# A change to a kernel

A Trainium2 kernel in raw Bass. Each change is traced through the code before it is run; then its result is given, and at the end why.

## The inputs

From the reference program:

~~~python
kernel_name = 'mk_prb_d1_jaxref_r4_0bb327'
_drawn_inputs = setup_inputs
def setup_inputs(seed: int=0):
    np.random.seed(seed)
    _w = jnp.asarray
    def _L0_attn_setup():
        import jax, jax.numpy as jnp
        import numpy as np
        H = 16
        SEG = 512
        DIL = 8
        BLOCK_M = 64
        key = jax.random.key(seed)
        k1, k2, k3 = jax.random.split(key, 3)
        B, M, D = (2, 2048, 256)
        x = jax.random.normal(k1, (B, M, D), dtype=jnp.float32)
        Wqkv = jax.random.normal(k2, (3 * D, D), dtype=jnp.float32) * 0.02
        Wout = jax.random.normal(k3, (D, D), dtype=jnp.float32) * 0.02
        return {'x': x, 'Wqkv': Wqkv, 'Wout': Wout}
    _L0_attn_in = _L0_attn_setup()
    def _L0_ffn_setup():
        import jax, jax.numpy as jnp
        import numpy as np
        HIDDEN = 256
        INTER = 1024
        key = jax.random.key(seed)
        k1, k2, k3, k4, k5 = jax.random.split(key, 5)
        hidden_states = jax.random.normal(k1, (4, 512, HIDDEN), dtype=jnp.float32)
        W1 = jax.random.normal(k2, (HIDDEN, INTER), dtype=jnp.float32) * (1.0 / np.sqrt(HIDDEN))
        b1 = jax.random.normal(k3, (INTER,), dtype=jnp.float32) * 0.02
        W2 = jax.random.normal(k4, (INTER, HIDDEN), dtype=jnp.float32) * (1.0 / np.sqrt(INTER))
        b2 = jax.random.normal(k5, (HIDDEN,), dtype=jnp.float32) * 0.02
        return {'hidden_states': hidden_states, 'W1': W1, 'b1': b1, 'W2': W2, 'b2': b2}
    _L0_ffn_in = _L0_ffn_setup()
    _d = {'L0_attn_x': _L0_attn_in['x'], 'L0_attn_Wqkv': _L0_attn_in['Wqkv'], 'L0_attn_Wout': _L0_attn_in['Wout'], 'L0_ffn_W1': _L0_ffn_in['W1'], 'L0_ffn_b1': _L0_ffn_in['b1'], 'L0_ffn_W2': _L0_ffn_in['W2'], 'L0_ffn_b2': _L0_ffn_in['b2']}
    _x0 = _d['L0_attn_x']
    _d['L0_attn_x'] = jax.random.normal(jax.random.fold_in(jax.random.key(seed), 1), (16, 1024, 256), dtype=_x0.dtype)
    del _x0
    return _d
def setup_inputs(seed=0):
    import zlib
    import numpy as np
    out = dict(_drawn_inputs(seed))
    spreads = {}
    factors = {'L0_attn_Wqkv': 5.357, 'L0_attn_Wout': 5.332, 'L0_ffn_b1': 4.93, 'L0_ffn_b2': 3.541}
    for name, (base, spread) in spreads.items():
        noise = np.random.default_rng([zlib.crc32(name.encode()), seed]).standard_normal(out[name].shape)
        drawn = base * np.exp(spread * noise) if base else spread * noise
        out[name] = jnp.asarray(drawn.astype(out[name].dtype))
    for name, factor in factors.items():
        out[name] = (out[name] * factor).astype(out[name].dtype)
    return out
~~~

## The kernel

This version passes the check below. Parts that the changes do not touch are left out, as marked.

~~~python
from contextlib import ExitStack
import concourse.bass as bass
from concourse import mybir
F32 = mybir.dt.float32
F32R = mybir.dt.float32r
ALU = mybir.AluOpType
ACT = mybir.ActivationFunctionType
AX = mybir.AxisListType
P = 128
H = 16
HD = 16
SEG = 512
DIL = 8
BLOCK_M = 64
KEYS = SEG // DIL
T = SEG // P
NB = SEG // BLOCK_M
PB = P // NB
PAIRS = H // 2
PW = 2 * HD
PR = 3 * PW
QUADS = 2
D = H * HD
DH = D // P
EPS = 1e-5
GUARD = 1e-10
def ln_attention_ffn(nc, x, wq_t, wkv_t, wout_t, w1, b1, w2, b2, out):
    NSEG = x.shape[0] * x.shape[1] // SEG
    INTER = w1.shape[1]
    NH = INTER // P
    SCALE = float(HD) ** -0.5
    HBUF = 4
    LAG = 2
    EARLY = 5
    YB = 2
    PAIR_ORDER = [half * (PAIRS // 2) + j for j in range(PAIRS // 2) for half in range(DH)]
    Q_PACKED = 16 * 3
    K_PACKED = 16 * 3
# ... lines 39 to 43 left out
    with ExitStack() as ctx:
        def sb(name, shape, dt):
            return ctx.enter_context(nc.sbuf_tensor(name, shape, dt))
        def sem(name):
            return ctx.enter_context(nc.semaphore(name))
# ... lines 49 to 63 left out
        yt_dram = nc.dram_tensor("yt_dram", [P // PW, PW, P // PW, DH, T, PW], F32).ap()
# ... lines 65 to 71 left out
        xt_dram = nc.dram_tensor("xt_dram", [D // PW, PW, P // PW, P], F32).ap()
# ... lines 73 to 75 left out
        q_part = [sb(f"q_{n}", [P, DH, SEG], F32R) for n in ("hi", "lo")]
        q_pack = sb("q_pack", [P, PAIRS, SEG], F32R)
        kv = sb("kv", [P, 2 * D], F32)
        v = sb("v", [P, 2, PAIRS, PW], F32)
# ... lines 80 to 82 left out
        k_dram = nc.dram_tensor("k_dram", [2, PAIRS // 2, PW, DH * P], F32).ap()
# ... lines 84 to 89 left out
        den_dram = nc.dram_tensor("den_dram", [P // PW, 2, QUADS, SEG], F32).ap()
        rden_dram = nc.dram_tensor("rden_dram", [P // PW, 2, QUADS, SEG], F32).ap()
# ... lines 92 to 104 left out
        def bank(name):
            return ctx.enter_context(nc.psum_tensor(name, [P, SEG], F32))
        misc_banks = ctx.enter_context(nc.psum_tensor("misc", [P, 2, SEG], F32))
        misc = [misc_banks[:, i] for i in range(2)]
        h_bank = [bank(f"h_bank{i}") for i in range(2)]
        s_banks = ctx.enter_context(nc.psum_tensor("s_banks", [P, 2, SEG], F32))
# ... lines 111 to 113 left out
        def key_banks(s):
            return (s_bank[0], s_bank[1]) if isinstance(s, int) and s == -2 else (misc[1], misc[0])
# ... lines 116 to 122 left out
        consts_made = sem("consts_made")
# ... lines 124 to 144 left out
        first_keys_var = sem("first_keys_var")
# ... lines 146 to 170 left out
        k_packed = sem("k_packed")
        pack_zeroed = sem("pack_zeroed")
        v_ready = sem("v_ready")
        k_hi = sem("k_hi")
# ... lines 175 to 193 left out
        h_hi = sem("h_hi")
        h_lo = sem("h_lo")
        h_used = sem("h_used")
        y_psum = sem("y_psum")
# ... lines 198 to 202 left out
        def pair_order(s):
            return (0, 2, 1, 3, 4, 5, 6, 7) if isinstance(s, int) and s == -1 else PAIR_ORDER
        def score_bank(s, n):
            if isinstance(s, int) and s == -1 and n in (2, 3):
                return misc[n % 2]
            return s_bank[n % 2]
        def query_banks(s):
            return y_bank if isinstance(s, int) and s == -2 else h_bank
        def past(count):
            return max(count, 0) if isinstance(count, int) else count
        def iterations(eng, first_step, lead_step, step):
            def fixed(s):
                step(s, s % 2, s >= 0, 0 <= s + 1 < NSEG, s + 2 < NSEG, s + 3 < NSEG)
            first_step()
            lead_step()
            for s in range(2):
                fixed(s)
            with eng.Fori(1, NSEG // 2 - 2) as half:
                step(half * 2, 0, True, True, True, True)
                step(half * 2 + 1, 1, True, True, True, True)
            for s in range(NSEG - 4, NSEG):
                fixed(s)
        def tiles(s, par):
            return T if isinstance(s, int) and s == 0 else T + 1 - par
        def tile_steps(s, ffn):
            if isinstance(s, int) and s == -1:
                return {i: i for i in range(LAG, EARLY)}, {i: i - LAG for i in range(LAG, EARLY)}
            if isinstance(s, int) and s == 0:
                return {LAG + 1: EARLY + LAG}, {LAG + 2 * i: EARLY - LAG + i for i in range(NH - EARLY)}
            if not ffn:
                return {}, {}
            return {i: i for i in range(LAG, NH)}, {i: i - LAG for i in range(LAG, NH)}
        def tail_tiles(s, attention):
            if isinstance(s, int) and s < 0:
                return 0, [(0, 1), (EARLY, EARLY + 1)][s + 2]
            return s + 1, (0, 1) if attention else ()
        def w1_half(tile, half):
            return tile[:, :, half * (INTER // 2):(half + 1) * (INTER // 2)]
        def w2_half(tile, half):
            return tile[:, half * (NH // 2):(half + 1) * (NH // 2)]
        def f32(tile):
            return tile.bitcast(F32)
        def by_tensor(s):
            return isinstance(s, int) and s <= 0
        def later(s):
            return not (isinstance(s, int) and s == 0)
        def key_tiles(s):
            return (4, 6, 7) if isinstance(s, int) and s == 0 else (3, 5, 6)
        def by_rows(s):
            return isinstance(s, int) and s == NSEG - 1
        def block_order(tile):
            return tile.rearrange("p (i t n) -> p t i n", i=P // PW, t=T)
        def token_order(tile):
            return tile.rearrange("p (t i n) -> p t i n", i=P // PW, t=T)
        block = ctx.enter_context(nc.Block())
        @block.sync
        def _(sp):
            def load_x(seg, par):
                sp.dma_start(x_raw[:, par], x_rows[seg]).then_inc(x_loaded[par], 16)
            def load_keys(seg):
                sp.dma_start(x_keys[:], x_key_rows[bass.ds(seg * KEYS, P)]).then_inc(x_keys_loaded, 16)
            def first_step():
                load_keys(0)
                for half, loaded in enumerate((x_first_half, x_loaded[0])):
                    rows = slice(half * (T // 2), (half + 1) * (T // 2))
                    sp.dma_start(x_raw[:, 0, rows], x_rows[0][:, rows]).then_inc(loaded, 16)
                sp.dma_start(wkv_raw, wkv_t.rearrange("(c p) n -> p c n", p=P)).then_inc(wkv_loaded, 16)
                sp.dma_start(wq_raw, wq_t.rearrange("(c p) n -> p c n", p=P)).then_inc(wq_loaded, 16)
                load_x(1, 1)
                sp.dma_start(w1_raw, w1.rearrange("(c p) n -> p c n", p=P)).then_inc(w1_loaded, 16)
                sp.dma_start(w2_raw, w2.rearrange("(c p) n -> p c n", p=P)).then_inc(w2_loaded, 16)
                sp.dma_start(b1_cols[:], b1).then_inc(const_loaded, 16)
                sp.dma_start(b2_rows[:], b2.partition_broadcast(P)).then_inc(const_loaded, 16)
                wout_heads = wout_t.rearrange("(c j a d) n -> c a j d n", c=DH, a=2, d=HD)
                for c in range(DH):
                    for a in range(2):
                        sp.dma_start(wout_raw[a::2, c], wout_heads[c, a]).then_inc(wout_loaded, 16)
            def keys_to_dram(s):
                sp.wait_ge(k_hi, s + 3)
                sp.dma_start(k_dram[0].rearrange("j d n -> (j d) n"),
                             f32(k_part[0][:]).rearrange("p c n -> p (c n)")).then_inc(k_out, 16)
                sp.wait_ge(k_lo, s + 3)
                sp.dma_start(k_dram[1].rearrange("j d n -> (j d) n"),
                             f32(k_part[1][:]).rearrange("p c n -> p (c n)")).then_inc(k_out, 16)
            def pack_keys(s):
                sp.wait_ge(k_out, (s + 2) * 32)
                for r, part in enumerate((0, 0, 1)):
                    sp.dma_start(f32(k_pack[PW * r:PW * (r + 1)]).rearrange("d j c n -> d j (c n)"),
                                 k_dram[part].rearrange("j d n -> d j n")).then_inc(k_packed, 16)
            def pack(s, j):
                if j == 0:
                    sp.wait_ge(q_hi, (s + 3) * DH)
                    sp.wait_ge(q_lo, (s + 3) * DH)
                for r, part in enumerate((0, 1, 0)):
                    sp.dma_start(f32(q_pack[PW * r:PW * (r + 1), j::PAIRS // 2, :]),
                                 f32(q_part[part][PW * j:PW * (j + 1)])).then_inc(pair_packed[j], 16)
            def den_to_dram(s):
                sp.wait_ge(num_den_ready, (s + 1) * QUADS)
                for a in range(2):
                    sp.dma_start(den_dram[:, a], num_den[1 - a::PW, :, a]).then_inc(den_out, 16)
            def den_spread(s):
                sp.wait_ge(den_out, (s + 1) * 32)
                sp.dma_start(den[:], den_dram.rearrange("j a q (c n) -> (j a q c) n", c=P // H)).then_inc(den_in, 16)
                sp.dma_start(num_den[1::2, :, 0], num_den[1::2, :, 1]).then_inc(num_merged, 16)
            def rden_to_dram(s):
                sp.wait_ge(rden_ready, s + 1)
                sp.dma_start(rden_dram.rearrange("j a q (c n) -> (j a q c) n", c=P // H), rden[:]).then_inc(rden_out, 16)
            def rden_spread(s):
                sp.wait_ge(rden_out, (s + 1) * 16)
                for j in range(P // PW):
                    sp.dma_start(rden_rows[PW * j:PW * (j + 1)].rearrange("p q n -> p (q n)"),
                                 rden_dram[j].rearrange("a q n -> a (q n)").unsqueeze(0).to_broadcast([HD, 2, QUADS * SEG])
                                 ).then_inc(rden_rows_in, 16)
            def lead_step():
                sp.wait_ge(xn_ready, 1)
                load_x(2, 0)
                sp.wait_ge(xn_keys_ready, 2)
                load_keys(2)
                keys_to_dram(-1)
                pack_keys(-1)
                pack(-1, 0)
                den_to_dram(0)
                pack(-1, 1)
                den_spread(0)
                pack(-1, 2)
                pack(-1, 3)
            def blocks_to_dram(s):
                sp.wait_ge(z_ready, s)
                for i in range(P // PW):
                    sp.dma_start(xt_dram[:, :, i].rearrange("j c n -> c j n"),
                                 z[PW * i:PW * (i + 1)].rearrange("c j t n -> c j (t n)")).then_inc(xt_out, 16)
            def transposed_in(s):
                sp.wait_ge(xt_out, s * 64)
                sp.dma_start(xt_raw[:], xt_dram.rearrange("(a j) c i n -> (j c) a (i n)", a=DH)).then_inc(xt_in, 16)
            def load_again(s, par):
                sp.wait_ge(y_stored[par], (s - par) * 8)
                sp.dma_start(x_b2[:, par], x_rows[s]).then_inc(x_again[par], 16)
            def y_to_dram(s):
                sp.wait_ge(y_ready, (s + 1) * YB)
                for j in range(P // PW):
                    sp.dma_start(yt_dram[:, :, j].rearrange("i n a t c -> n i (a t c)"),
                                 y_blocks[PW * j:PW * (j + 1)].rearrange("n i a t c -> n i (a t c)")).then_inc(y_out, 16)
            def y_from_dram(s):
                sp.wait_ge(y_out, (s + 1) * 64)
                sp.dma_start(y_mem[:, 1], yt_dram.rearrange("i n j a t c -> (i n) (j a t c)")).then_inc(y_in, 16)
            def store(s, par):
                sp.wait_ge(y_added, (s + 1) * DH)
                sp.dma_start(out_rows[s], x_b2[:, par]).then_inc(y_stored[par], 16)
            def step(s, par, ffn, attention, norm, load):
                if norm and not by_tensor(s):
                    blocks_to_dram(s)
                if ffn:
                    rden_to_dram(s)
                if norm and not by_tensor(s):
                    transposed_in(s)
                if isinstance(s, int) and s == 0:
                    rden_spread(s)
                if load:
                    sp.wait_ge(xn_ready, s + 2)
                    load_x(s + 3, 1 - par)
                if load and par == 1:
                    sp.wait_ge(xn_keys_ready, s + 3)
                    load_keys(s + 3)
                if ffn and not (isinstance(s, int) and s == 0):
                    rden_spread(s)
                if ffn and later(s):
                    y_to_dram(s - 1)
                if norm:
                    keys_to_dram(s)
                if ffn and not by_rows(s):
                    load_again(s, par)
                if ffn and later(s):
                    y_from_dram(s - 1)
                if norm:
                    pack(s, 0)
                    pack_keys(s)
                    pack(s, 1)
                if attention:
                    den_to_dram(s + 1)
                if norm:
                    pack(s, 2)
                if attention:
                    den_spread(s + 1)
                if norm:
                    pack(s, 3)
                if ffn and later(s):
                    store(s - 1, 1 - par)
                if attention and not norm:
                    load_again(s + 1, 1 - par)
                if by_rows(s):
                    for t in (slice(0, 2), slice(2, 3)):
                        sp.wait_ge(y_ready, s * YB + t.start // 2 + 1)
                        sp.dma_start(out_rows[s][:, t], x_b2[:, par, t]).then_inc(y_stored[par], 16)
            iterations(sp, first_step, lead_step, step)
            sp.wait_ge(y_stored[0], 16 * (NSEG // 2))
            sp.wait_ge(y_stored[1], 16 * (NSEG // 2 + 2))
        @block.gpsimd
        def _(pool):
            pool.memset(minus_half[:], -0.5).then_inc(consts_made, 1)
            pool.memset(eps[:], EPS).then_inc(consts_made, 1)
            pool.memset(identity[:], 0.0).then_inc(identity_zero, 1)
            pool.wait_ge(identity_zero, 1)
            pool.affine_select(out=identity[:], in_=identity[:], compare_op=ALU.not_equal, fill=1.0,
                               base=0, pattern=[[-1, P]], channel_multiplier=1).then_inc(consts_made, 1)
            pool.wait_ge(consts_made, 3)
            pool.memset(f32(k_pack[PR:P]).rearrange("p j c n -> p (j c n)"), 0.0).then_inc(pack_zeroed, 1)
            pool.wait_ge(pack_zeroed, 1)
            pool.memset(f32(q_pack[PR:P]).rearrange("p n t -> p (n t)"), 0.0).then_inc(pack_zeroed, 1)
            pool.wait_ge(pack_zeroed, 2)
            def inverse_deviation(s, par):
                pool.wait_ge(stats_ready, s + 1)
                pool.wait_ge(xn_ready, past(s))
                pool.wait_ge(consts_made, 3)
                w = tiles(s, par)
                pool.tensor_tensor(var_eps[:, 0:w], mean_var[:, 0:w, 1], eps[:, 0:w], ALU.add).then_inc(var_ready, 1)
                pool.wait_ge(var_ready, s + 1)
                pool.tensor_tensor(rstd[:, 0:w], var_eps[:, 0:w], minus_half[:, 0:w],
                                   ALU.pow).then_inc(rstd_ready, 1)
            def hidden_lo(s, i):
                n = s * NH + i
                pool.wait_ge(h_ready, n + 1)
                pool.wait_ge(h_hi, n + 1)
                pool.wait_ge(h_used, past(n - HBUF + 1))
                pool.tensor_tensor(h_part[1][:, i % HBUF], h_full[:, i % HBUF], f32(h_part[0][:, i % HBUF]),
                                   ALU.subtract).then_inc(h_lo, 1)
            def attention_out(s, quad):
                pool.wait_ge(rden_rows_in, (s + 1) * 64)
                pool.wait_ge(num_merged, (s + 1) * 16)
                pool.wait_ge(att_hi, past((s - 1) * QUADS + quad + 1))
                pool.tensor_tensor(att[:, quad], num_den[:, quad, 0], rden_rows[:, quad], ALU.mult).then_inc(att_ready, 1)
            def attention_lo(s, quad, par):
                pool.wait_ge(att_ready, s * QUADS + quad + 1)
                pool.wait_ge(att_hi, s * QUADS + quad + 1)
                pool.tensor_tensor(att_part[1][:, quad], att[:, quad], f32(att_part[0][:, quad]),
                                   ALU.subtract).then_inc(att_lo, 1)
            def residual(s, par):
                if isinstance(s, int) and s == 0:
                    pool.wait_ge(const_loaded, 32)
                pool.wait_ge(x_again[par], (s - par) * 8 + 16)
                pool.tensor_tensor(x_b2[:, par], x_b2[:, par],
                                   b2_rows[:].unsqueeze(1).to_broadcast([P, T, D]), ALU.add).then_inc(x_b2_ready, 1)
            def step(s, par, ffn, attention, norm, load):
                first, _ = tile_steps(s, ffn)
                for i in range(LAG, NH):
                    if i in first:
                        hidden_lo(past(s), first[i])
                    if i == 2 and ffn and later(s):
                        residual(s - 1, 1 - par)
                    if i == 3 and by_rows(s):
                        residual(s, par)
                if attention and ffn:
                    for quad in range(QUADS):
                        attention_out(s, quad)
                    for quad in range(QUADS):
                        attention_lo(s, quad, par)
                segment, tail = tail_tiles(s, attention)
                for i in tail:
                    hidden_lo(segment, i)
                if load:
                    inverse_deviation(s + 3, 1 - par)
            def first_keys_deviation():
                pool.wait_ge(first_keys_stats, 1)
                pool.wait_ge(consts_made, 3)
                pool.tensor_tensor(var_eps[:, T:T + 1], mean_var[:, T:T + 1, 1], eps[:, T:T + 1],
                                   ALU.add).then_inc(first_keys_var, 1)
                pool.wait_ge(first_keys_var, 1)
                pool.tensor_tensor(rstd[:, T:T + 1], var_eps[:, T:T + 1], minus_half[:, T:T + 1],
                                   ALU.pow).then_inc(first_keys_rstd, 1)
                pool.wait_ge(first_keys_rstd, 1)
            def first_step():
                first_keys_deviation()
                inverse_deviation(0, 0)
                for half in range(2):
                    pool.wait_ge(w1_hi[half], 1)
                    if half == 1:
                        inverse_deviation(1, 1)
                        pool.wait_ge(xn_ready, 2)
                    pool.tensor_tensor(w1_half(w1s[1], half), w1_half(w1_raw, half), f32(w1_half(w1s[0], half)),
                                       ALU.subtract).then_inc(w1_lo[half], 1)
                pool.wait_ge(w2_hi[0], 1)
                pool.tensor_tensor(w2_half(w2s[1], 0), w2_half(w2_raw, 0), f32(w2_half(w2s[0], 0)),
                                   ALU.subtract).then_inc(w2_lo[0], 1)
            def lead_step():
                for i in range(4):
                    hidden_lo(0, i)
                hidden_lo(0, 4)
                inverse_deviation(2, 0)
                hidden_lo(0, EARLY)
                hidden_lo(0, EARLY + 1)
            iterations(pool, first_step, lead_step, step)
        @block.scalar
        def _(act):
            def weight_hi(raw, hi, loaded, count, done):
                act.wait_ge(loaded, count)
                act.copy(hi, raw).then_inc(done, 1)
            def hidden(s, i):
                n = s * NH + i
                if isinstance(n, int) and n == 0:
                    act.wait_ge(const_loaded, 32)
                act.wait_ge(h_psum, n + 1)
                act.wait_ge(h_lo, past(n - HBUF + 1))
                act.wait_ge(h_used, past(n - HBUF + 1))
                act.activation(h_part[0][:, i % HBUF], h_bank[i % 2][:], ACT.Relu,
                               bias=b1_cols[:, i:i + 1]).then_inc(h_hi, 1)
                act.activation(h_full[:, i % HBUF], h_bank[i % 2][:], ACT.Relu,
                               bias=b1_cols[:, i:i + 1]).then_inc(h_ready, 1)
            def exponential(s, n):
                pair = pair_order(s)[n]
                act.wait_ge(s_shifted, (s + 1) * PAIRS + n + 1)
                act.activation(w_exp[:, pair], w_exp[:, pair], ACT.Exp).then_inc(w_ready, 1)
            def attention_hi(s, quad, par):
                act.wait_ge(att_ready, s * QUADS + quad + 1)
                act.wait_ge(y_psum, past(s * YB))
                act.copy(att_part[0][:, quad], att[:, quad]).then_inc(att_hi, 1)
            def attention_drain(s, quad):
                n = (s + 1) * QUADS + quad + 1
                act.wait_ge(pv_psum, n)
                act.wait_ge(att_ready, past(n - QUADS))
                act.copy(num_den[:, quad], pv_banks[quad][:]).then_inc(num_den_ready, 1)
            def keys_hi(s):
                act.wait_ge(xkey_psum, s + 4)
                act.wait_ge(kv_psum, past(s + 2))
                act.copy(xkey[0][:].rearrange("p c k -> p (c k)"),
                         key_banks(s)[0][:, 0:DH * P]).then_inc(xkey_hi, 2)
            def transposed_hi(s, par):
                act.wait_ge(h_psum, past((s + 1) * NH))
                if not by_tensor(s):
                    act.wait_ge(xt_in, s * 16)
                for c in range(DH):
                    if by_tensor(s):
                        act.wait_ge(xt_psum, (s + 2) * DH + c + 1)
                        act.copy(xt[0][:, par, c], misc[c][:]).then_inc(xt_hi, 1)
                    else:
                        act.copy(token_order(xt[0][:, par, c]), block_order(xt_raw[:, c])).then_inc(xt_hi, 1)
            def queries_hi(s, m):
                act.wait_ge(q_psum, (s + 2) * DH + m + 1)
                act.copy(q_part[0][:, m], query_banks(s)[m][:]).then_inc(q_hi, 1)
            def pair_keys_hi(s, par):
                act.wait_ge(k_ready, s + 3)
                act.copy(k_part[0][:], k_full[:, par]).then_inc(k_hi, 1)
            def first_step():
                weight_hi(wkv_raw, wkv[0][:], wkv_loaded, 16, wkv_hi)
                keys_hi(-2)
                weight_hi(wq_raw, wq[0][:], wq_loaded, 16, wq_hi)
                transposed_hi(-2, 0)
                weight_hi(w1_half(w1_raw, 0), w1_half(w1s[0], 0), w1_loaded, 16, w1_hi[0])
                weight_hi(w1_half(w1_raw, 1), w1_half(w1s[0], 1), w1_loaded, 16, w1_hi[1])
                queries_hi(-2, 0)
                weight_hi(w2_half(w2_raw, 0), w2_half(w2s[0], 0), w2_loaded, 16, w2_hi[0])
                pair_keys_hi(-2, 0)
                queries_hi(-2, 1)
                weight_hi(w2_half(w2_raw, 1), w2_half(w2s[0], 1), w2_loaded, 16, w2_hi[1])
            def lead_step():
                hidden(0, 0)
                hidden(0, 1)
                exponential(-1, 0)
                hidden(0, 2)
                exponential(-1, 1)
                hidden(0, 3)
                exponential(-1, 2)
                exponential(-1, 3)
                transposed_hi(-1, 1)
                exponential(-1, 4)
                exponential(-1, 5)
                act.wait_ge(s_psum, PAIRS)
                pair_keys_hi(-1, 1)
                hidden(0, 4)
                weight_hi(wout_raw, wout[0][:], wout_loaded, 64, wout_hi)
                exponential(-1, 6)
                exponential(-1, 7)
                for m in range(DH):
                    queries_hi(-1, m)
                attention_drain(-1, 0)
                attention_drain(-1, 1)
                hidden(0, EARLY)
                hidden(0, EARLY + 1)
            def step(s, par, ffn, attention, norm, load):
                first, _ = tile_steps(s, ffn)
                for i in range(LAG, NH - 1):
                    if i == key_tiles(s)[0] and norm and par == 0:
                        keys_hi(s)
                    if attention:
                        exponential(s, i - LAG)
                    if i in first:
                        hidden(past(s), first[i])
                    if i == 5 and not attention:
                        for quad in range(QUADS):
                            attention_hi(s, quad, par)
                if norm:
                    pair_keys_hi(s, par)
                    transposed_hi(s, par)
                if NH - 1 in first:
                    hidden(s, NH - 1)
                if attention:
                    exponential(s, PAIRS - 3)
                if attention:
                    exponential(s, PAIRS - 2)
                if attention:
                    exponential(s, PAIRS - 1)
                if norm:
                    for m in range(DH):
                        queries_hi(s, m)
                if attention and ffn:
                    for quad in range(QUADS):
                        attention_hi(s, quad, par)
                if attention:
                    attention_drain(s, 0)
                segment, tail = tail_tiles(s, attention)
                if attention and not norm:
                    attention_drain(s, 1)
                for i in tail:
                    hidden(segment, i)
                if norm:
                    attention_drain(s, 1)
                if ffn and not attention:
                    act.wait_ge(y_ready, s * YB + 3)
                    act.dma_start(out_rows[s][:, 3], x_b2[:, par, 3]).then_inc(y_stored[par], 16)
            iterations(act, first_step, lead_step, step)
        @block.vector
        def _(dve):
            def weight_lo(raw, hi, lo, hi_made, done):
                dve.wait_ge(hi_made, 1)
                dve.tensor_tensor(lo[:], raw, f32(hi[:]), ALU.subtract).then_inc(done, 1)
            dve.memset(k_mask_t[:], 0.0).then_inc(masks_zero, 1)
            dve.memset(v[:].rearrange("p s n d -> p (s n d)"), 1.0).then_inc(masks_zero, 1)
            dve.wait_ge(masks_zero, 2)
            for b in range(2):
                rows = slice(b * KEYS, (b + 1) * KEYS)
                dve.memset(k_mask_t[rows].rearrange("p (a b d) -> p a b d", b=2, d=HD)[:, :, b, :],
                           SCALE).then_inc(masks_made, 1)
            dve.wait_ge(k_mask_psum, 1)
            dve.tensor_copy(k_mask[:], s_bank[1][:, 0:P]).then_inc(masks_made, 1)
            def stats_of(s):
                return stats_second if isinstance(s, int) and s == 1 else stats
            def statistics(s, par):
                dve.wait_ge(x_loaded[par], (s - par) * 8 + 16)
                for t in range(T):
                    op = dve.bn_stats(stats_of(s)[:, t], x_raw[:, par, t])
                if par == 0:
                    dve.wait_ge(x_keys_loaded, s * 8 + 16)
                    op = dve.bn_stats(stats[:, T], x_keys[:])
                op.then_inc(stats_part, 1)
            def mean_variance(s, par):
                for t in range(tiles(s, par)):
                    op = dve.bn_aggr(mean_var[:, t], stats_of(s)[:, t])
                op.then_inc(stats_ready, 1)
            def statistics_done(s):
                dve.wait_ge(stats_part, s + 1)
                dve.wait_ge(var_ready, past(s))
            def normalise_keys(s):
                dve.wait_ge(stats_ready, s + 1)
                dve.wait_ge(rstd_ready, s + 1)
                dve.wait_ge(xkey_psum, past(s))
                keys_normalised()
            def keys_normalised():
                dve.tensor_scalar(xn_keys[:], x_keys[:], mean_var[:, T, 0:1], rstd[:, T:T + 1],
                                  ALU.subtract, ALU.mult).then_inc(xn_keys_ready, 2)
            def keys_lo(s):
                dve.wait_ge(xkey_hi, s + 4)
                dve.tensor_tensor(xkey[1][:].rearrange("p c k -> p (c k)"), key_banks(s)[0][:, 0:DH * P],
                                  f32(xkey[0][:]).rearrange("p c k -> p (c k)"),
                                  ALU.subtract).then_inc(xkey_lo, 2)
            def drain_kv(s):
                dve.wait_ge(kv_psum, s + 4)
                dve.tensor_copy(kv[:], key_banks(s)[1][:]).then_inc(kv_ready, 2)
            def mask_k(s):
                dve.wait_ge(kt_psum, s + 4)
                kt = key_banks(s)[0][:, 0:DH * P].rearrange("p (c s k) -> p c s k", c=DH, s=2)
                for seg in range(2):
                    dve.tensor_tensor(k_full[:, seg].rearrange("p c (a k) -> p c a k", a=2),
                                      kt[:, :, seg].unsqueeze(2).to_broadcast([P, DH, 2, KEYS]),
                                      k_mask[:].rearrange("p (a k) -> p a k", a=2).unsqueeze(1).to_broadcast(
                                          [P, DH, 2, KEYS]), ALU.mult).then_inc(k_ready, 1)
            def normalise(s, par):
                dve.wait_ge(stats_ready, s + 1)
                dve.wait_ge(rstd_ready, s + 1)
                if isinstance(s, int) and s <= 3:
                    dve.wait_ge(xt_psum, s * DH)
                else:
                    dve.wait_ge(z_ready, s - 3)
                for t in range(T):
                    op = dve.tensor_scalar(xn[:, t], x_raw[:, par, t], mean_var[:, t, 0:1], rstd[:, t:t + 1],
                                           ALU.subtract, ALU.mult)
                    if isinstance(s, int) and s == 0 and t < T - 1:
                        op.then_inc(xn_part, 1)
                op.then_inc(xn_ready, 1)
            def transpose_blocks(s):
                dve.wait_ge(xn_ready, s + 3)
                dve.transpose(z[:].rearrange("p j t n -> p t j n"),
                              xn[:].rearrange("p t (j n) -> p t j n", n=PW)).then_inc(z_ready, 1)
            def shift_scores(s, n):
                pair = pair_order(s)[n]
                ps = score_bank(s, n).rearrange("p (t n i) -> p t n i", t=T, n=NB)
                dve.wait_ge(s_psum, (s + 1) * PAIRS + n + 1)
                dve.tensor_reduce(s_max[:, pair], ps.rearrange("p t n i -> p n t i"), AX.XY,
                                  ALU.max).then_inc(max_ready, 1)
                if n == 0:
                    dve.wait_ge(pv_psum, past((s + 1) * QUADS))
                dve.wait_ge(max_ready, (s + 1) * PAIRS + n + 1)
                top = s_max[:, pair].unsqueeze(1).unsqueeze(3).to_broadcast([P, T, NB, PB])
                dve.tensor_tensor(w_exp[:, pair].rearrange("p (t n i) -> p t n i", t=T, n=NB), ps, top,
                                  ALU.subtract).then_inc(s_shifted, 1)
            def invert_den(s):
                dve.wait_ge(den_in, (s + 1) * 16)
                dve.tensor_scalar(den[:], den[:], GUARD, None, ALU.add).then_inc(den_guarded, 1)
                dve.wait_ge(den_guarded, s + 1)
                dve.wait_ge(rden_out, past(s * 16))
                dve.reciprocal(rden[:], den[:]).then_inc(rden_ready, 1)
# ... lines 711 to 723 left out
            def transposed_lo(s, par):
                for c in range(DH):
                    dve.wait_ge(xt_hi, (s + 2) * DH + c + 1)
                    if by_tensor(s):
                        dve.tensor_tensor(xt[1][:, par, c], misc[c][:], f32(xt[0][:, par, c]),
                                          ALU.subtract).then_inc(xt_lo, 1)
                    else:
                        dve.tensor_tensor(token_order(xt[1][:, par, c]), block_order(xt_raw[:, c]),
                                          token_order(f32(xt[0][:, par, c])), ALU.subtract).then_inc(xt_lo, 1)
            def keys_projected_lo(s, par):
                dve.wait_ge(k_hi, s + 3)
                dve.tensor_tensor(k_part[1][:], k_full[:, par], f32(k_part[0][:]), ALU.subtract).then_inc(k_lo, 1)
            def queries_lo(s, m):
                dve.wait_ge(q_hi, (s + 2) * DH + m + 1)
                dve.tensor_tensor(q_part[1][:, m], query_banks(s)[m][:], f32(q_part[0][:, m]),
                                  ALU.subtract).then_inc(q_lo, 1)
            def pair_values(s, par):
                dve.wait_ge(kv_ready, s + 3)
                dve.wait_ge(pv_psum, past((s + 1) * QUADS))
                for a in range(2):
                    dve.tensor_copy(
                        v[a * KEYS:(a + 1) * KEYS, par].rearrange("p n (d a) -> p n d a", a=2)[:, :, :, a],
                        kv[par * KEYS:(par + 1) * KEYS, D:].rearrange("p (n a d) -> p n a d", a=2, d=HD)[:, :, a, :]
                    ).then_inc(v_ready, 1)
            def add_residual(s, par):
                dve.wait_ge(x_b2_ready, s + 1)
                dve.wait_ge(y_in, (s + 1) * 16)
                for a in range(DH):
                    rows = x_b2[:, par, :, a * P:(a + 1) * P].rearrange("p t (j c) -> p t j c", c=PW)
                    dve.tensor_tensor(rows, y_back[:, :, a].rearrange("p j t c -> p t j c"), rows,
                                      ALU.add).then_inc(y_added, 1)
# ... lines 755 to 834 left out
            def lead_step():
                for n in range(PAIRS):
                    if n == 0:
                        dve.wait_ge(w1_lo[0], 1)
                    if n == 2:
                        queries_lo(-2, 1)
                        dve.wait_ge(w1_lo[1], 1)
                    if n == 4:
                        dve.wait_ge(w2_lo[0], 1)
                    if n == 6:
                        weight_lo(w2_half(w2_raw, 1), w2_half(w2s[0], 1), w2_half(w2s[1], 1), w2_hi[1], w2_lo[1])
                        transposed_lo(-1, 1)
                        keys_projected_lo(-1, 1)
                        pair_values(-2, 0)
                    shift_scores(-1, n)
                weight_lo(wout_raw, wout[0], wout[1], wout_hi, wout_lo)
                for m in range(DH):
                    queries_lo(-1, m)
                statistics(2, 0)
                statistics_done(2)
                mean_variance(2, 0)
                pair_values(-1, 1)
            iterations(dve, first_step, lead_step, step)
        @block.tensor
        def _(pe):
            def three_products(ps, pairs, start, stop, alone=True):
                for c, (stationary, moving) in enumerate(pairs):
                    for n, (a, b) in enumerate(((0, 0), (0, 1), (1, 0))):
                        mm = pe.matmul(ps, stationary[a], moving[b], start=start and c == 0 and n == 0,
                                       stop=stop and c == len(pairs) - 1 and n == 2, skip_group_check=not alone)
                return mm
# ... lines 866 to 878 left out
            def second_product(s, i, parts=(0, 1), last=False):
# ... lines 880 to 884 left out
                if 0 in parts:
                    pe.wait_ge(h_hi, n + 1)
                    pe.wait_ge(h_lo, n + 1)
                for b in parts:
                    if i == 0:
# ... lines 890 to 921 left out
            def scores(s, n):
                pair = PAIR_ORDER[n]
                if n % 2 == 0:
                    pe.wait_ge(pair_packed[n // 2], (s + 1) * Q_PACKED)
                if n == 0:
                    pe.wait_ge(num_den_ready, past((s + 1) * QUADS))
                    pe.wait_ge(k_packed, (s + 1) * K_PACKED)
                pe.wait_ge(s_shifted, past((s + 1) * PAIRS + n - 1))
                if isinstance(s, int) and s == 0 and n == 0:
                    pe.wait_ge(pack_zeroed, 2)
                pe.matmul(s_bank[n % 2], k_pack[:, pair % (PAIRS // 2), pair // (PAIRS // 2)], q_pack[:, pair], start=True,
                          stop=True).then_inc(s_psum, 1)
            def first_scores(group, queries_made, shifted):
                pe.wait_ge(k_lo, 1)
                pe.wait_ge(q_lo, queries_made)
                pe.wait_ge(s_shifted, shifted)
                for n, (a, b) in enumerate(((0, 0), (0, 1), (1, 0))):
                    for place in group:
                        half, j = divmod(pair_order(-1)[place], PAIRS // DH)
                        mm = pe.matmul(score_bank(-1, place), k_part[a][PW * j:PW * (j + 1), half],
                                       q_part[b][PW * j:PW * (j + 1), half], start=n == 0, stop=n == 2)
                        if n == 2:
                            mm.then_inc(s_psum, 1)
# ... lines 945 to 965 left out
            def transpose_keys(s):
                pe.wait_ge(xn_keys_ready, s + 4)
                pe.wait_ge(num_den_ready, past((s + 1) * QUADS))
                for c in range(DH):
                    mm = pe.transpose(key_banks(s)[0][:, c * P:(c + 1) * P], xn_keys[:, c * P:(c + 1) * P], identity[:])
                mm.then_inc(xkey_psum, 2)
# ... lines 972 to 990 left out
            def transpose_k(s):
                pe.wait_ge(kv_ready, s + 4)
                for m in range(DH):
                    mm = pe.transpose(key_banks(s)[0][:, m * P:(m + 1) * P], kv[:, m * P:(m + 1) * P], identity[:])
                mm.then_inc(kt_psum, 2)
            def queries(s, par, m):
                if isinstance(s, int) and s == -2:
                    pe.wait_ge(wq_lo, 1)
                pe.wait_ge(xt_hi, (s + 3) * DH)
                pe.wait_ge(xt_lo, (s + 3) * DH)
                if isinstance(s, int) and s == -1:
                    pe.wait_ge(h_ready, EARLY)
                elif not (isinstance(s, int) and s == -2):
                    pe.wait_ge(h_ready, past(s * NH + NH - 1 + m))
                three_products(query_banks(s)[m][:], [([w[:, c, m * P:(m + 1) * P] for w in wq],
                                               [x_[:, par, c] for x_ in xt]) for c in range(DH)],
                               True, True).then_inc(q_psum, 1)
            def weighted_values_waits(s, par, norm):
                pe.wait_ge(v_ready, (s + 2) * 2)
                pe.wait_ge(w_ready, (s + 2) * PAIRS)
                if norm and by_tensor(s):
                    pe.wait_ge(xt_lo, (s + 3) * DH)
                elif norm and par == 0:
                    pe.wait_ge(k_ready, s + 4)
            def weighted_values(s, quad, par):
                for j in range(PAIRS // QUADS):
                    pair = quad * (PAIRS // QUADS) + j
                    for a in range(2):
                        rows = slice(a * KEYS, (a + 1) * KEYS)
                        mm = pe.matmul(pv_banks[quad][PW * j:PW * (j + 1), a], v[rows, 1 - par, pair], w_exp[rows, pair],
                                       start=True, stop=True)
                mm.then_inc(pv_psum, 1)
# ... lines 1023 to 1073 left out
            def first_step():
                transpose_keys(-2)
                transpose_x(-2, 0)
                keys_values(-2)
                queries(-2, 0, 0)
                transpose_k(-2)
                queries(-2, 0, 1)
            def lead_step():
                first_scores(range(4), 1, 0)
                first_product(0, 0, 0, False)
                first_product(0, 1, 0, False)
                first_product(0, 2, 0)
                first_scores((4, 5), DH, 2)
                first_product(0, 3, 0)
                second_product(0, 0)
                pe.wait_ge(s_shifted, 4)
                transpose_x(-1, 1)
                second_product(0, 1)
                first_scores((6, 7), DH, 6)
                first_product(0, 4, 0)
                second_product(0, 2)
                for m in range(DH):
                    queries(-1, 1, m)
                weighted_values_waits(-1, 1, True)
                weighted_values(-1, 0, 1)
                weighted_values(-1, 1, 1)
                first_product(0, EARLY, 0)
                first_product(0, EARLY + 1, 0)
            iterations(pe, first_step, lead_step, step)
def kernel(L0_attn_x, L0_attn_Wqkv, L0_attn_Wout, L0_ffn_W1, L0_ffn_b1, L0_ffn_W2, L0_ffn_b2):
# ... lines 1104 to 1119 left out
    args = [nc.dram_tensor(name, a.shape, mybir.dt.from_np(a.dtype), kind="ExternalInput").ap()
            for name, a in arrays.items()]
    out = nc.dram_tensor("out", arrays["x"].shape, F32, kind="ExternalOutput").ap()
# ... lines 1123 to 1126 left out
~~~

## The check

Each version is built for the chip and then run in the instruction-level simulator with its race detector on. The run must end, and the outputs must be finite and agree with the reference within bounds. A version can fail by a data race, a semaphore race, a deadlock, NaN or inf, wrong values, a read of memory that it has not written, or a refusal by the build. The simulator fills memory that was never written with NaN and refuses most reads of bytes that still belong to an earlier tile.

## Change 1, to the kernel above

~~~diff
--- before.py
+++ after.py
@@ -406,9 +406,6 @@
                                base=0, pattern=[[-1, P]], channel_multiplier=1).then_inc(consts_made, 1)
             pool.wait_ge(consts_made, 3)
             pool.memset(f32(k_pack[PR:P]).rearrange("p j c n -> p (j c n)"), 0.0).then_inc(pack_zeroed, 1)
-            pool.wait_ge(pack_zeroed, 1)
-            pool.memset(f32(q_pack[PR:P]).rearrange("p n t -> p (n t)"), 0.0).then_inc(pack_zeroed, 1)
-            pool.wait_ge(pack_zeroed, 2)
             def inverse_deviation(s, par):
                 pool.wait_ge(stats_ready, s + 1)
                 pool.wait_ge(xn_ready, past(s))
@@ -485,6 +482,9 @@
             def lead_step():
                 for i in range(4):
                     hidden_lo(0, i)
+                pool.wait_ge(h_lo, 4)
+                pool.memset(f32(q_pack[PR:P]).rearrange("p n t -> p (n t)"), 0.0).then_inc(pack_zeroed, 1)
+                pool.wait_ge(pack_zeroed, 2)
                 hidden_lo(0, 4)
                 inverse_deviation(2, 0)
                 hidden_lo(0, EARLY)
~~~

### Trace

1. The diff, hunk by hunk.
- Hunk 1 (pool prologue): removes `pool.wait_ge(pack_zeroed, 1)`, the memset of `q_pack[PR:P]` with its increment, and `pool.wait_ge(pack_zeroed, 2)`. The memset of `k_pack[PR:P]` keeps its `then_inc(pack_zeroed, 1)`.
- Hunk 2 (pool `lead_step`): after `hidden_lo(0, 0..3)` adds `pool.wait_ge(h_lo, 4)`, the same `q_pack[PR:P]` memset with increment, and `pool.wait_ge(pack_zeroed, 2)`. Touches partitions 96..127 of `q_pack` (PR = 96), and the semaphores `pack_zeroed` and `h_lo`.

2. Who else writes `q_pack`? `pack(s, j)` writes `q_pack[PW * r:PW * (r + 1), ...]` for r = 0, 1, 2, which is partitions 0..95. `pack(-1, j)` on sp can now overlap the memset in time. The memset covers 96..127, so the partitions are disjoint. The operand itself is unchanged: SBUF, GpSimd, start partition 96.

3. Who reads `q_pack[96:128]`? `scores` reads `q_pack[:, pair]` on all 128 partitions. `first_scores` in the pe `lead_step` reads `k_part` and `q_part` only. `iterations` runs `lead_step`, then `fixed(0)`, so the first packed read is `scores(0, 0)`. It holds `pe.wait_ge(pack_zeroed, 2)`. The semaphore goes 0, 1, 2 and has only two printed incrementers, so 2 needs both memsets complete. Scores at s = 1, in the `Fori` trips and at s = 28, 29 and 30 come later in the pe stream, behind that wait, and no printed line rewrites these partitions. The pe `step` is left out, so its call order is not visible; the diff does not alter it.

4. Waits removed with the block: `pack_zeroed >= 1` and `pack_zeroed >= 2`. The second returns in `lead_step`. The first is gone. Are the two increments now unordered? The k memset is the last prologue instruction. It is followed by `first_keys_deviation` (waits `first_keys_var >= 1`, `first_keys_rstd >= 1` on pool's own later instructions), the weight subtractions and four `hidden_lo`. Then `pool.wait_ge(h_lo, 4)` waits for the completion of those four before the q memset issues. The Trainium skill, GPSIMD Engine Reference, warns that consecutive Pool instructions are no barrier between Q7 cores, and says an instruction completes only when all eight cores are done. The Trainium skill, Advanced Engine Details and Errata, gives no stronger ordering. The PSUM page of the Trainium skill calls the GpSimd queue strict FIFO. A completed later `hidden_lo` over all 128 partitions therefore means each core has passed its share of the k memset.

5. Can a remaining wait be met by different increments? Every remaining wait on `pack_zeroed` asks for 2, the total. Whichever increment lands first, the wait passes only with both, so no ambiguous threshold exists.

6. Data neighbours of the k memset. The following pool instructions touch `var_eps`, `mean_var`, `eps`, `rstd`, with `consts_made >= 3` still waited. None touches `k_pack`. `pack_keys(-1)` writes partitions 0..95 of `k_pack`. The reader of 96..127 is again `scores(0, 0)`, guarded by the value 2.

7. The new wait `h_lo >= 4`. `hidden_lo(0, i)` increments `h_lo` by 1; i = 0..3 gives 1, 2, 3, 4. The next increment, `hidden_lo(0, 4)`, issues after this wait, so 4 is met by exactly these four. Do they depend on anything behind the memset? They need `h_ready` and `h_hi` up to 4 from act `hidden(0, 0..3)`, with `h_used >= past(n - 3)` = 0. Those need `h_psum` up to 4 from `first_product(0, 0..3)` in the pe `lead_step`. The printed pe wait on `pack_zeroed` comes after `lead_step`, so no cycle forms.

8. Does the memset share bytes with `h_part`, `h_full` or raw weights? `q_pack = sb("q_pack", [P, PAIRS, SEG], F32R)` is its own tensor. Lines 49 to 104 are partly left out, so views such as `w1_raw` that might alias `q_pack` cannot be checked. If such a view existed, the passing code would already have its prologue memset unordered against the weight loads in sp `first_step`. By the new position pool has also finished its `w1_lo` and `w2_lo[0]` work.

9. After the memset, `pool.wait_ge(pack_zeroed, 2)` depends only on pool's own two memsets. `hidden_lo(0, 4)` follows with `h_used >= 1` as before; it is merely delayed.

10. Weighing. No count changes, no cycle appears, and the written partitions are disjoint from the DMA writes. The riskiest new access is the late memset of `q_pack[96:128]` against the matmul in `scores(0, 0)`, closed by `pe.wait_ge(pack_zeroed, 2)`. The remaining risk is the dropped wait between the two increments, covered by steps 4 and 5. The version should pass.

Verdict before the run: it passes the check (chance of passing: 88 in 100).

### Result

The version failed with a data race.

~~~text
RaceCondition: Serialization hazard (Pool instruction with Q7 core 0 writing SBUF partitions 96-111 then Pool instruction with Q7 core 6 writing SBUF partitions 96-111): the earlier instruction is Pool instruction #10 and engine Pool is only synchronized with Pool instructions through #9 when the current instruction issues; two Q7 cores both reading, or both writing, the same 16 SBUF partitions at the same time can corrupt data and hang the Pool engine (seen on trn2 hardware). Make the Pool engine wait for the earlier instruction's completion before it issues the current one.
Earlier instruction:
I-541 :  PL Memset wait:S[consts_made]>=3 out=[dt.float32@k_pack_set+98304:[[1024, 32], [1, 1024]]] mode=Const constant=0  update:S[pack_zeroed]++1
Current instruction:
I-544 :  PL TensorTensor wait:S[consts_made]>=3 out=[dt.float32@var_eps_set+4:[[5, 128], [1, 1]]] in=[dt.float32@mean_var_set+9:[[10, 128], [2, 1]], dt.float32@eps_set+4:[[5, 128], [1, 1]]] op=AluOpType.add  update:S[first_keys_var]++1
~~~

## Trying a fix

The earlier instruction, I-541 (#10), is the memset of `k_pack[PR:P]`: 98304 = 96 * 1024, and 32 partitions. Cores count from the operand's start, so core 0 writes 96-111. The current one, I-544, is the `ALU.add` into `var_eps` in `first_keys_deviation`; it starts at partition 0, so core 6 writes 96-111. Different tensors still share those partitions. Its `consts_made` wait for 3 counts only increments before the memset, hence synchronization through #9. Removing `pool.wait_ge(pack_zeroed, 1)` set this off; the later `wait_ge(h_lo, 4)` comes too late. Pool must see the memset complete before the add issues. Waiting directly after the memset protects every follower. The moved `q_pack` memset has the same start, but `h_lo` 4 precedes it and `pack_zeroed` 2 follows.

~~~diff
--- before.py
+++ after.py
@@ -407,4 +407,5 @@
             pool.wait_ge(consts_made, 3)
             pool.memset(f32(k_pack[PR:P]).rearrange("p j c n -> p (j c n)"), 0.0).then_inc(pack_zeroed, 1)
+            pool.wait_ge(pack_zeroed, 1)
             def inverse_deviation(s, par):
                 pool.wait_ge(stats_ready, s + 1)
~~~

The restored wait is met by the `k_pack` memset alone, so the add issues after its completion. The `q_pack` increment is ordered behind that wait, and `scores(0, 0)` still needs 2, so no count changes and no cycle forms. The remaining risk is the late `q_pack` memset: a second hazard there may have been hidden, but `h_lo` 4 and `pack_zeroed` 2 bracket it. That risk looks small. Chance of passing: 93 in 100.

The patched version passed the check.

The run confirms that a completion wait directly after the `k_pack` memset removes the reported hazard, and no second fault showed; the patched version was not run on a chip. The patch cures the fault. It gives up only the overlap of that memset with later Pool work, which the kernel before the change did not have either, and keeps the `q_pack` memset in `lead_step`.

## Why change 1 failed

The deciding rule comes from the message: two Q7 cores must not both write, or both read, the same 16 partitions at once, whatever the tensors. The Trainium skill, GPSIMD Engine Reference, agrees that consecutive Pool instructions are no barrier. Before the change, `pool.wait_ge(pack_zeroed, 1)` and `pool.wait_ge(pack_zeroed, 2)` protected these lines. The message reports corruption and hangs on trn2.

The trace in hindsight. Step 6 went wrong: "The following pool instructions touch `var_eps`, `mean_var`, `eps`, `rstd`" and "None touches `k_pack`." It found the right neighbour but compared tensors only, assuming that separate bytes need no order on Pool.

Step 4 listed the removed waits but tested only memset against memset. "The second returns in `lead_step`" hid that both had left the prologue. Step 10 carried that narrower risk forward.

The code showed the pattern. Before the change, each `[PR:P]` memset has a wait for earlier Pool work before it and a wait for its own completion after it. The change rebuilt that fence for the moved memset with `pool.wait_ge(h_lo, 4)` and `pool.wait_ge(pack_zeroed, 2)`, though no data links it to `hidden_lo`. The `k_pack` memset kept only its leading wait. The counts in steps 3, 5 and 7 hold, and the patched version passed with the moved memset in place.

To carry over. When a change removes or moves waits or instructions on Pool, look for two Pool compute instructions whose operands start at different partitions, such as a memset of partitions 96..127 and an add that starts at partition 0, in either order. Where different Q7 cores would both write, or both read, the same 16 partitions, check that Pool still waits for the earlier one's completion before it issues the later one. Make this check even when the two instructions touch different tensors.
